# A change to a kernel

A Trainium2 kernel in Tile for eight cores. Each change is traced through the code before it is run; then its result is given, and at the end why.

## The inputs

From the reference program:

~~~python
kernel_name = 'mk_seq_preln_d1_jaxref_r4_21166e'
_drawn_inputs = setup_float32
def setup_float32(seed: int=0):
    np.random.seed(seed)
    _w = jnp.asarray
    def _L0_attn_setup():
        import jax, jax.numpy as jnp
        import numpy as np
        N_EMBED = 512
        N_HEAD = 16
        HEAD_DIM = N_EMBED // N_HEAD
        BATCH, SEQ = (2, 512)
        def _rotate_half(t):
            d = t.shape[-1] // 2
            x1, x2 = (t[..., :d], t[..., d:])
            return jnp.concatenate([-x2, x1], axis=-1)
        key = jax.random.key(0)
        k1, k2, k3 = jax.random.split(key, 3)
        x = jax.random.normal(k1, (BATCH, SEQ, N_EMBED), dtype=jnp.float32)
        w_attn = jax.random.normal(k2, (N_EMBED, (N_HEAD + 2) * HEAD_DIM), dtype=jnp.float32) * N_EMBED ** (-0.5)
        w_out = jax.random.normal(k3, (N_EMBED, N_EMBED), dtype=jnp.float32) * N_EMBED ** (-0.5)
        return {'x': x, 'w_attn': w_attn, 'w_out': w_out}
    _L0_attn_in = _L0_attn_setup()
    def _L0_ffn_setup():
        import jax, jax.numpy as jnp
        import numpy as np
        SEQ, BS, D, F, E = (256, 2, 512, 512, 8)
        key = jax.random.key(0)
        ks = jax.random.split(key, 8)
        s = 0.02
        return {'hidden_states': jax.random.normal(ks[0], (SEQ, BS, D), jnp.float32), 'router_w': jax.random.normal(ks[1], (D, E), jnp.float32) * s, 'gate_w': jax.random.normal(ks[2], (E, D, F), jnp.float32) * s, 'up_w': jax.random.normal(ks[3], (E, D, F), jnp.float32) * s, 'down_w': jax.random.normal(ks[4], (E, F, D), jnp.float32) * s, 'shared_gate_w': jax.random.normal(ks[5], (D, F), jnp.float32) * s, 'shared_up_w': jax.random.normal(ks[6], (D, F), jnp.float32) * s, 'shared_down_w': jax.random.normal(ks[7], (F, D), jnp.float32) * s}
    _L0_ffn_in = _L0_ffn_setup()
    _d = {'L0_attn_x': _L0_attn_in['x'], 'L0_attn_w_attn': _L0_attn_in['w_attn'], 'L0_attn_w_out': _L0_attn_in['w_out'], 'L0_ffn_router_w': _L0_ffn_in['router_w'], 'L0_ffn_gate_w': _L0_ffn_in['gate_w'], 'L0_ffn_up_w': _L0_ffn_in['up_w'], 'L0_ffn_down_w': _L0_ffn_in['down_w'], 'L0_ffn_shared_gate_w': _L0_ffn_in['shared_gate_w'], 'L0_ffn_shared_up_w': _L0_ffn_in['shared_up_w'], 'L0_ffn_shared_down_w': _L0_ffn_in['shared_down_w']}
    _x0 = _d['L0_attn_x']
    _d['L0_attn_x'] = jax.random.normal(jax.random.fold_in(jax.random.key(0), 1), (8, 512, 512), dtype=_x0.dtype)
    del _x0
    return _d
def setup_float32(seed=0):
    import zlib
    import numpy as np
    out = dict(_drawn_inputs(seed))
    spreads = {}
    factors = {'L0_ffn_router_w': 2.862,
     'L0_ffn_gate_w': 2.704,
     'L0_ffn_up_w': 2.676,
     'L0_ffn_down_w': 2.676}
    for name, (base, spread) in spreads.items():
        noise = np.random.default_rng([zlib.crc32(name.encode()), seed]).standard_normal(out[name].shape)
        drawn = base * np.exp(spread * noise) if base else spread * noise
        out[name] = jnp.asarray(drawn.astype(out[name].dtype))
    for name, factor in factors.items():
        out[name] = (out[name] * factor).astype(out[name].dtype)
    return out
def setup_inputs():
    return {k: jnp.asarray(v).astype(jnp.bfloat16) for k, v in setup_float32(0).items()}
~~~

## The kernel

This version passes the check below. Parts that the changes do not touch are left out, as marked.

~~~python
import contextlib
import ml_dtypes
import numpy as np
import concourse.bass as bass
import concourse.tile as tile
from concourse import mybir
from concourse.libnrt import PhysicalAddress, get_dma_mask_from_physical, logical_to_physical_core_id
BF = mybir.dt.bfloat16
F32 = mybir.dt.float32
I32 = mybir.dt.int32
I16 = mybir.dt.int16
ACT = mybir.ActivationFunctionType
ALU = mybir.AluOpType
AX = mybir.AxisListType
ENG = mybir.EngineType
# ... lines 16 to 24 stand in the diff
EPS = 1e-5
ROUNDS = (512 + CAP - 1) // CAP
BIG = 4096.0
def input_shard_spec():
    return {"L0_attn_x": (("core_a", "core_b", "hbm"), None, None)}
def _consts():
    bf = ml_dtypes.bfloat16
    pos = (10000.0 ** ((-2.0 * np.arange(0, HD, 2, dtype=np.float32) - 1.0) / HD)).astype(np.float32)
    ang = np.arange(512, dtype=np.float32)[:, None] * pos[None, :]
    cos, sin = np.cos(ang).T, np.sin(ang).T
    cosT = np.tile(cos, (8, 1))
    sinT = np.tile(np.concatenate([-sin, sin], 0), (4, 1))
    trig = np.concatenate([cosT, sinT], 1).astype(np.float32)
    ident = np.eye(128)
    tri = np.triu(np.ones((128, 128)), 1)
    ones = np.ones((128, 128))
    sel = np.zeros((128, 5, 32))
# ... lines 42 to 45 left out
    msk = np.zeros((128, 128))
    msk[:, [0, 1, 32, 33]] = 1.0
    base = np.tile(CAP * np.arange(8.0) / 128, (128, 1))
    mats = np.concatenate([ident, tri, ones, sel.reshape(128, 160), msk, base], axis=1).astype(bf)
    w8 = np.tile(np.tile(8.0 - np.arange(8), 4)[None, :], (128, 1))
    part = np.arange(128.0)[:, None] + 128 * np.arange(8.0)[None, :]
# ... lines 52 to 58 stand in the diff
    nc = tc.nc
    x = ins["L0_attn_x"]
    out = outs[0]
    trigc, matsc, f32c, slotc = _consts()
    trig_d = nc.inline_tensor(trigc, name="trigc")
    mats_d = nc.inline_tensor(matsc, name="matsc")
    f32_d = nc.inline_tensor(f32c, name="f32c")
    slot_d = nc.inline_tensor(slotc, name="slotc")
    with tc.tile_pool(name="const", bufs=1) as cp, tc.tile_pool(name="wts", bufs=1) as wp, tc.tile_pool(name="keep", bufs=1) as kp:
        hx = cp.tile([128, 8, 512], BF, name="hx")
        x_sb, hs = hx[:, 0:4, :], hx[:, 4:8, :]
        mt = cp.tile([128, matsc.shape[1]], BF, name="mt")
        fc32 = cp.tile([128, f32c.shape[1]], F32, name="fc32")
        sl16 = cp.tile([128, NSLOT], I16, name="sl16")
        wo = wp.tile([128, 4, 512], BF, name="wo")
        wr = wp.tile([128, 4, 8], BF, name="wr")
        wsg, wsu, wsd = (wp.tile([128, 4, 512], BF, name=n) for n in ("wsg", "wsu", "wsd"))
        weg, weu, wed = ([wp.tile([128, 4, 512], BF, name=f"{n}{e}") for e in range(m)] for n, m in (("weg", NE), ("weu", NE), ("wed", EARLY)))
        ident, tri, ones = (mt[:, 128 * i : 128 * (i + 1)] for i in range(3))
        sel = mt[:, 384:544].rearrange("p (c m) -> p c m", m=32)
        msk = mt[:, 544:672]
        base128 = mt[:, 672:680]
        ident32 = fc32[:, 0:128]
        w8 = fc32[:, 128:160].rearrange("p (t e) -> p t e", e=8)
        partid = fc32[:, 160:168]
# ... lines 84 to 97 stand in the diff
        slotrow = rrow[:].bitcast(I16)[:, 0:512]
        flag = kp.tile([1, 1], F32, name="flag")
        bad = kp.tile([1, 1], I32, name="bad")
# ... lines 101 to 106 stand in the diff
        xg = kp.tile([128, 4, NSLOT], BF, name="xg")
        def outproj(tb, pw):
            tsl = slice(tb * 128, tb * 128 + 128)
            for c in range(4):
                nc.tensor.matmul(pw, lhsT=attnT[:, c, tsl], rhs=wo[:, c, :], start=c == 0, stop=False)
            nc.tensor.matmul(pw, lhsT=ident, rhs=x_sb[:, tb, :], start=False, stop=True)
        def ln2_stats(pw, sp):
# ... lines 114 to 116 left out
            nc.vector.bn_stats(out=st[:], in_=pw)
            nc.vector.bn_aggr(out=mv[:], in_=st[:])
            nc.vector.tensor_scalar(out=rs[:], in0=mv[:, 1:2], scalar1=EPS, scalar2=None, op0=ALU.add)
            nc.gpsimd.tensor_tensor(out=rs[:], in0=rs[:], in1=mhalf4[:, 0:1], op=ALU.pow)
            return mv, rs
        def ln2_shift(mv, rs, sp):
            nm = sp.tile([128, 1], F32, name="nm")
            nc.gpsimd.tensor_scalar(out=nm[:], in0=mv[:, 0:1], scalar1=rs[:], scalar2=-1.0, op0=ALU.mult, op1=ALU.mult)
            return nm
        def ln2_norm(src, mv, rs, sp):
            n2f = sp.tile([128, 512], F32, name="t1")
            nc.vector.tensor_scalar(out=n2f[:], in0=src, scalar1=mv[:, 0:1], scalar2=rs[:], op0=ALU.subtract, op1=ALU.mult)
            return n2f
        def ln2(tb, pw, sp):
            mv, rs = ln2_stats(pw, sp)
            nc.vector.tensor_copy(out=x1[:, tb, :], in_=pw)
            n2f = ln2_norm(x1[:, tb, :], mv, rs, sp)
            nc.gpsimd.tensor_copy(out=n2[:, 0, tb, :], in_=n2f[:])
            nc.gpsimd.tensor_tensor(out=n2[:, 1, tb, :], in0=n2f[:], in1=n2[:, 0, tb, :], op=ALU.subtract)
        def transp(tb, hl, pt, act):
            for dc in range(4):
                nc.tensor.transpose(pt[:, dc, :], n2[:, hl, tb, dc * 128 : (dc + 1) * 128], ident)
            if act:
                nc.scalar.copy(out=n2T[:, hl, :, tb * 128 : tb * 128 + 128], in_=pt[:])
            else:
                nc.vector.tensor_copy(out=n2T[:, hl, :, tb * 128 : tb * 128 + 128], in_=pt[:])
        def shared_gu_mm(qh, fc, p, parts=(0, 1)):
            hsl = slice(qh * 256, qh * 256 + 256)
            for i in parts:
# ... lines 146 to 166 stand in the diff
        def route_a(pl, sp, ties):
            mxl = sp.tile([128, 4], F32, name="mxl", bufs=1)
            nc.vector.reduce_max(out=mxl[:], in_=pl[:], axis=AX.X)
            nc.scalar.activation(out=sc[:], in_=mxl[:], func=ACT.Tanh, scale=0.5)
            mxb = mxl[:].unsqueeze(2).broadcast_to([128, 4, 8])
            if ties:
                eq = sp.tile([128, 4, 8], F32, name="eq", bufs=1)
                nc.vector.tensor_tensor(out=eq[:], in0=pl[:], in1=mxb, op=ALU.is_equal)
                nc.vector.tensor_tensor(out=eq[:], in0=eq[:], in1=w8, op=ALU.mult)
                em = sp.tile([128, 4], F32, name="em", bufs=1)
                nc.vector.reduce_max(out=em[:], in_=eq[:], axis=AX.X)
                nc.vector.tensor_tensor(out=oh[:], in0=em[:].unsqueeze(2).broadcast_to([128, 4, 8]), in1=w8, op=ALU.is_equal)
# ... lines 179 to 184 stand in the diff
                    nc.tensor.matmul(ppos[:, tb, :], lhsT=ones, rhs=base128, start=True, stop=False)
                for t2 in range(tb):
                    nc.tensor.matmul(ppos[:, tb, :], lhsT=ones, rhs=oh[:, t2, :], start=t2 == 0 and not base, stop=False)
                nc.tensor.matmul(ppos[:, tb, :], lhsT=tri, rhs=oh[:, tb, :], start=tb == 0 and not base, stop=True)
        def slots_fast(ppos, sp):
            t1 = sp.tile([128, 4, 8], F32, name="rt1", bufs=1)
            nc.vector.tensor_tensor(out=t1[:], in0=ppos[:], in1=oh[:], op=ALU.mult)
# ... lines 192 to 205 stand in the diff
                nc.scalar.activation(out=xs[:, tb, :], in_=n2[:, 0, tb, :], func=ACT.Copy, scale=sc[:, tb : tb + 1])
        def build_g():
            for h in range(2):
# ... lines 209 to 246 stand in the diff
                nc.sync.dma_start(out=t[:], in_=ins[f"L0_ffn_shared_{k}_w"][:, :].rearrange("(c p) n -> p c n", p=128))
            nc.sync.dma_start(out=wr[:], in_=ins["L0_ffn_router_w"][:, :].rearrange("(c p) n -> p c n", p=128))
            nc.sync.dma_start(out=sl16[:], in_=slot_d[:, :])
            for e in range(NE):
                for t, k in ((weg, "gate"), (weu, "up")):
                    nc.sync.dma_start(out=t[e][:], in_=ins[f"L0_ffn_{k}_w"][e, :, :].rearrange("(c p) n -> p c n", p=128))
            for e in range(EARLY):
                nc.sync.dma_start(out=wed[e][:], in_=ins["L0_ffn_down_w"][e, :, :].rearrange("(c p) n -> p c n", p=128))
        with tc.tile_pool(name="att", bufs=1) as ap, tc.tile_pool(name="fr", bufs=2) as sp, contextlib.ExitStack() as stack:
            stack.enter_context(tc.manual_schedule())
            pp = stack.enter_context(tc.tile_pool(name="attp", bufs=1, space=PSUM))
            ring = stack.enter_context(contextlib.ExitStack())
            pr = ring.enter_context(tc.tile_pool(name="ringp", bufs=3, space=PSUM))
            def ps_tile():
                return pr.tile([128, 2, 512], F32, name="ps")
            wa = ap.tile([128, 4, 576], BF, name="wa")
            trig = ap.tile([128, 1024], F32, name="trig")
            xv = x[0, :, :].rearrange("(t p) d -> p t d", p=128)
# ... lines 265 to 270 left out
            nc.sync.dma_start(out=fc32[:], in_=f32_d[:, :])
            nc.sync.dma_start(out=trig[:], in_=trig_d[:, :])
            load_rest()
# ... lines 274 to 279 stand in the diff
                pw = ps_tile()
                nc.tensor.matmul(pw[:, 0, :], lhsT=wu[:, 0:128], rhs=wu[:], start=True, stop=True)
            xT = ap.tile([128, 4, 512], BF, name="xT")
            wk4 = ap.tile([128, 2, 4, 128], BF, name="wk4")
            c4 = ap.tile([128, 576], BF, name="c4")
            ck4 = ap.tile([128, 2, 128], BF, name="ck4")
            m4 = ap.tile([128, 512], BF, name="m4")
# ... lines 287 to 290 left out
            mm4 = ap.tile([128, 4, 128], BF, name="mm4")
            nc.vector.memset(mm4[:], 0.0)
            for tb in range(4):
                pt = pr.tile([128, 4, 128], BF, name="ps")
                for dc in range(4):
                    nc.tensor.transpose(pt[:, dc, :], x_sb[:, tb, dc * 128 : (dc + 1) * 128], ident)
                nc.scalar.copy(out=xT[:, :, tb * 128 : (tb + 1) * 128], in_=pt[:])
# ... lines 298 to 300 left out
            nc.vector.tensor_scalar(out=mm4[:, :, 0], in0=mv4[:, :, 0], scalar1=-1.0, scalar2=None, op0=ALU.mult)
            nc.vector.scalar_tensor_tensor(out=mm4[:, :, 1], in0=mv4[:, :, 0], scalar=-1.0, in1=mm4[:, :, 0], op0=ALU.mult, op1=ALU.subtract)
            nc.vector.tensor_copy(out=mm4[:, :, 32:34], in_=mm4[:, :, 0:2])
            nc.gpsimd.tensor_copy(out=wk4[:, 0, :, :].rearrange("p c (r d) -> p c r d", r=4), in_=wa[:, :, 512:544].unsqueeze(2).broadcast_to([128, 4, 4, 32]))
# ... lines 305 to 314 left out
            for j, sl in ((1, slice(512, 576)), (0, slice(0, 512))):
                pc = ps_tile()[:, 0, 0 : sl.stop - sl.start]
# ... lines 317 to 337 left out
                p = pp.tile([128, 512], F32, name="pm")
                proj(c, 0, p[:, 0:256], qh * 256, 256)
                return p[:, 0:256]
            def rope_el(c, qh, p):
                sl = slice(qh * 256, qh * 256 + 256)
                t1 = sp.tile([128, 512], F32, name="t1")
                t2 = sp.tile([128, 512], F32, name="t2")
# ... lines 345 to 358 left out
            t1 = sp.tile([128, 512], F32, name="t1")
            t2 = sp.tile([128, 512], F32, name="t2")
            H = (slice(0, 256), slice(256, 512))
            u1 = sp.tile([128, 512], F32, name="t1")
            u2 = sp.tile([128, 512], F32, name="t2")
# ... lines 364 to 387 left out
            def scores(u):
                qh, c, kp = u
# ... lines 390 to 438 left out
            def post_out(tb):
                pw = pp.tile([128, 512], F32, name="pm")
# ... lines 441 to 448 left out
                p = pp.tile([128, 512], F32, name="pm")[:].bitcast(BF).rearrange("p (a c n) -> p a c n", a=2, c=4)
# ... lines 450 to 453 left out
            def shared_gu(qh, fc):
                p = pp.tile([128, 2, 256], F32, name="pm")
                shared_gu_mm(qh, fc, p)
                shared_gu_act(qh, fc, p, sp)
            for i, c, qh in ((0, 1, 0), (1, 2, 0), (3, 3, 0), (4, 0, 1), (5, 1, 1), (7, 2, 1), (8, 3, 1)):
                at(i, lambda c=c, qh=qh: rope(c, qh))
# ... lines 460 to 465 left out
            at(13, lambda: check_max(pp.tile([128, 512], F32, name="pm")[:]))
# ... lines 467 to 469 left out
            units = [(qh, c, kp) for qh in range(2) for c in range(4) for kp in range(2)]
            for i, u in enumerate(units):
# ... lines 472 to 477 left out
                for f in fill.get(i, ()):
                    f()
                if 0 < i <= 8 and i % 2 == 0:
# ... lines 481 to 486 stand in the diff
            bank = [pq.tile([128, 512], F32, name=f"b{i}")[:] for i in range(6)]
            bank += [pp.tile([128, 512], F32, name=n)[:] for n in ("pm", "pzo")]
            pair = [b.rearrange("p (a n) -> p a n", a=2) for b in bank]
            half = [b.bitcast(BF)[:, 0:512].rearrange("p (c n) -> p c n", c=4) for b in bank]
            small = [b[:, 0:32].rearrange("p (t e) -> p t e", e=8) for b in bank]
            shared_gu_mm(0, 0, pair[0])
            pv_tr(1, 3, (0,), True)
            pv_tr(1, 3, (1,))
            shared_gu_act(0, 0, pair[0], sp)
            outproj(2, bank[4])
            s2 = ln2_stats(bank[4], sp)
            d2 = ln2_shift(*s2, sp)
            outproj(3, bank[5])
            s3 = ln2_stats(bank[5], sp)
            d3 = ln2_shift(*s3, sp)
            shared_gu_mm(0, 1, pair[1])
            shared_gu_mm(0, 2, pair[2])
            pl = small[6]
            logits(pl, 0)
            logits(pl, 1)
            f2 = ln2_norm(bank[4], *s2, sp)
            nc.scalar.activation(out=n2[:, 0, 2, :], in_=bank[4], func=ACT.Identity, scale=s2[1][:], bias=d2[:])
            nc.gpsimd.tensor_tensor(out=n2[:, 1, 2, :], in0=f2[:], in1=n2[:, 0, 2, :], op=ALU.subtract)
            f3 = ln2_norm(bank[5], *s3, sp)
            nc.scalar.activation(out=n2[:, 0, 3, :], in_=bank[5], func=ACT.Identity, scale=s3[1][:], bias=d3[:])
            nc.vector.tensor_tensor(out=n2[:, 1, 3, :], in0=f3[:], in1=n2[:, 0, 3, :], op=ALU.subtract)
            transp(2, 0, half[0], True)
            shared_gu_mm(0, 3, pair[3], (0,))
            transp(3, 0, half[7], True)
# ... lines 516 to 528 stand in the diff
                shared_gu_act(0, fc, pair[fc], sp, ths[fc - 1])
            for tb in (2, 3):
# ... lines 531 to 592 stand in the diff
            def arm_root(arm):
                lo = arm.logical - arm.logical % 8
                return [PhysicalAddress.from_phys(logical_to_physical_core_id(lo + r, arm.node_id_4), node_id=arm.node_id_4) for r in range(8)]
            def finish(cc):
                for arm in tc.SwitchCoreId([ENG.Pool, ENG.SP], n=256):
                    me = arm.logical % 8
                    peers = arm_root(arm)
                    root = peers[0]
                    if me:
                        for k, (dh, tb) in enumerate(chunks):
                            dsl = slice(dh * 256, dh * 256 + 256)
                            cc.remote_dma(rv[:, me - 1, tb, dsl], ob[:, tb, dsl], remote_sem=cc.sems[k], pid=root.pnc, routing_id=root.rid, dma_engine_mask=get_dma_mask_from_physical(arm.pa.phys, root.phys))
                    else:
                        cc.wait_entry_barrier(synchronizes=[rv[:]])
                        inc = sum(get_dma_mask_from_physical(p.phys, root.phys).bit_count() for p in peers[1:])
                        for k, (dh, tb) in enumerate(chunks):
# ... lines 609 to 624 stand in the diff
            with tc.collective(replica_groups=groups, shared_outs=[rv[:]], sems=len(chunks)) as cc:
                with tc.If(bv > 0, preferred_fallthrough_block=False) as cmp:
                    with tc.tile_pool(name="slows", bufs=1) as sp, tc.tile_pool(name="slowp", bufs=2, space=PSUM) as pp:
                        for c in range(4):
                            for h in range(4):
                                r = slice(h * 32, h * 32 + 32)
                                for qb in range(4):
                                    qsl = slice(qb * 128, qb * 128 + 128)
                                    p1 = pp.tile([128, 512], F32, name="pm")
                                    nc.tensor.matmul(p1[:], lhsT=qk[r, c, qsl], rhs=qk[r, 4, :], start=True, stop=True, tile_position=(h * 32, 0))
                                    m = sp.tile([128, 1], F32, name="m")
# ... lines 636 to 652 stand in the diff
                                        nc.tensor.matmul(po[r, :], lhsT=vt[:, kb, 0:32], rhs=ptS[:, kb, :], start=kb == 0, stop=kb == 3, tile_position=(0, h * 32))
                                    nc.vector.tensor_copy(out=attnT[r, c, qsl], in_=po[r, :])
                        for tb in range(4):
                            pw = pp.tile([128, 512], F32, name="pm")
                            outproj(tb, pw[:])
                            ln2(tb, pw[:], sp)
                            for hl in range(2):
                                transp(tb, hl, pp.tile([128, 4, 128], BF, name="pm"), False)
                        for qh in range(2):
                            for fc in range(4):
# ... lines 663 to 672 stand in the diff
                        route_a(pl, sp, True)
                        ppos = pp.tile([128, 4, 8], F32, name="ptt")
# ... lines 675 to 701 stand in the diff
~~~

## The check

Each version is built for the chip and then run in the instruction-level simulator with its race detector on. The run must end, and the outputs must be finite and agree with the reference within bounds. A version can fail by a data race, a semaphore race, a deadlock, NaN or inf, wrong values, a read of memory that it has not written, or a refusal by the build. The simulator fills memory that was never written with NaN and refuses most reads of bytes that still belong to an earlier tile. Tile gives a tile its slot at its first write; tiles of one tag take their slots in the order in which the code first writes them, while other ready work may be reordered; a deadlock over slots is found when the kernel is built. The race detector takes semaphore waits and drains, with what follows from them, as order. Queue order serves between TensorE's matmuls and transposes, except in the row-tile case below; on another engine it does not order a compute instruction's write after an earlier compute instruction's read, whatever the distance. It also counts as data races, when nothing orders them, two engines on one PSUM bank and 32-partition quadrant, reads included; two matmuls from different row tiles of one tiling mode into one bank and quadrant; and two Pool instructions in which different Q7 cores both read or both write the same 16 partitions, the cores being counted from each operand's start partition. A wait on an engine's compute instruction covers its earlier compute instructions. Most reads of SBUF or PSUM bytes last written under another tensor's name are refused, padding included.

## Change 1, to the kernel above

~~~diff
--- before.py
+++ after.py
@@ -16,9 +16,8 @@
 PSUM = bass.MemoryType.PSUM
 HD = 32
 NE = 8
-CAP = 96
+CAP = 128
 NSLOT = NE * CAP
-NK = NSLOT // 128
 EARLY = 1
 SCALE = HD ** -0.5
 SAFE = 70.0
@@ -52,7 +51,7 @@
     ab = np.zeros((128, 2))
     ab[[0, 2], 0] = ab[[1, 3], 1] = 1.0
     base = np.tile(np.tile(CAP * np.arange(8.0), 4)[None, :], (128, 1))
-    f32 = np.concatenate([ident, w8, part, ab, np.full((128, 4), EPS), np.full((128, 4), -0.5), base], axis=1).astype(np.float32)
+    f32 = np.concatenate([ident, w8, part, ab, np.full((128, 4), EPS), np.full((128, 4), -0.5), base, np.ones((128, 8))], axis=1).astype(np.float32)
     slots = np.tile(np.arange(NSLOT)[None, :], (128, 1)).astype(np.int16)
     return trig, mats, f32, slots
 def kernel(tc, ins, outs):
@@ -84,14 +83,15 @@
         mA, mB = fc32[:, 168:169], fc32[:, 169:170]
         eps4, mhalf4 = fc32[:, 170:174], fc32[:, 174:178]
         base = fc32[:, 178:210].rearrange("p (t e) -> p t e", e=8)
+        ones8 = fc32[:, 210:218]
         x1 = cp.tile([128, 4, 512], F32, name="x1")
         n2 = cp.tile([128, 2, 4, 512], BF, name="n2")
         n2T = cp.tile([128, 2, 4, 512], BF, name="n2T")
         ob, xs = n2[:, 0, :, :], n2[:, 1, :, :]
-        y = n2T[:].rearrange("p a b n -> p (a b) n")[:, 0:NK, :]
+        y = n2T[:, 0, :, :]
         qa = kp.tile([128, 9, 512], BF, name="qa")
         qk, attnT = qa[:, 0:5, :], qa[:, 5:9, :]
-        S = qa[:, 0:NK, :]
+        S, yT = qa[:, 0:4, :], qa[:].rearrange("p a n -> p (a n)")[:, 2048:4608].rearrange("p (a n) -> p a n", a=4)
         vt = kp.tile([128, 4, 33], BF, name="vt")
         rstd = kp.tile([128, 4], F32, name="rstd")
         rrow = kp.tile([128, 512], F32, name="rrow")
@@ -101,6 +101,10 @@
         sc = kp.tile([128, 4], F32, name="sc")
         slot = kp.tile([128, 4], F32, name="slot")
         rk = kp.tile([128, 4, 8], F32, name="rk")
+        first = kp.tile([128, 9], F32, name="first")
+        nums = kp.tile([1, 16], I32, name="nums")
+        dense = kp.tile([128, 2, 4], BF, name="dense")
+        ohw = kp.tile([128, 4, 8], BF, name="ohw")
         oh = kp.tile([128, 4, 8], BF, name="oh")
         G = kp.tile([128, 4, NSLOT], BF, name="G")
         he = G[:].rearrange("p a n -> p (a n)").rearrange("p (e f s) -> p e f s", e=NE, f=4)
@@ -146,21 +150,16 @@
                 w = (wsg, wsu)[i]
                 for dc in range(4):
                     nc.tensor.matmul(p[:, i, :], lhsT=w[:, dc, fc * 128 : (fc + 1) * 128], rhs=n2T[:, 0, dc, hsl], start=dc == 0, stop=dc == 3)
-        def shared_gu_tanh(p, sp):
-            th = sp.tile([128, 256], F32, name="th")
-            nc.scalar.activation(out=th[:], in_=p[:, 0, :], func=ACT.Tanh, scale=0.5)
-            return th
-        def shared_gu_act(qh, fc, p, sp, th=None):
-            hsl = slice(qh * 256, qh * 256 + 256)
-            th = th or shared_gu_tanh(p, sp)
-            ga = sp.tile([128, 256], F32, name="ga")
-            nc.vector.scalar_tensor_tensor(out=ga[:], in0=th[:], scalar=1.0, in1=p[:, 0, :], op0=ALU.add, op1=ALU.mult)
-            nc.vector.scalar_tensor_tensor(out=hs[:, fc, hsl], in0=ga[:], scalar=0.5, in1=p[:, 1, :], op0=ALU.mult, op1=ALU.mult)
-        def shared_down(tb, dsl, pd, start=True):
+        def shared_gu_silu(p, sp):
+            g = sp.tile([128, 256], F32, name="g")
+            nc.scalar.activation(out=g[:], in_=p[:, 0, :], func=ACT.Silu)
+            return g
+        def shared_gu_act(qh, fc, p, sp, g=None):
+            g = g or shared_gu_silu(p, sp)
+            nc.vector.tensor_tensor(out=hs[:, fc, qh * 256 : qh * 256 + 256], in0=g[:], in1=p[:, 1, :], op=ALU.mult)
+        def shared_down(tb, dsl, pd):
             for fc in range(4):
-                nc.tensor.matmul(pd, lhsT=hs[:, fc, tb * 128 : tb * 128 + 128], rhs=wsd[:, fc, dsl], start=start and fc == 0, stop=fc == 3)
-        def shared_add(tb, dsl, pd):
-            nc.vector.tensor_tensor(out=x1[:, tb, dsl], in0=pd, in1=x1[:, tb, dsl], op=ALU.add)
+                nc.tensor.matmul(pd, lhsT=hs[:, fc, tb * 128 : tb * 128 + 128], rhs=wsd[:, fc, dsl], start=fc == 0, stop=False)
         def logits(pl, tb):
             for i in range(8):
                 nc.tensor.matmul(pl[:, tb, :], lhsT=n2T[:, i // 4, i % 4, tb * 128 : (tb + 1) * 128], rhs=wr[:, i % 4, :], start=i == 0, stop=i == 7)
@@ -179,6 +178,9 @@
             else:
                 nc.vector.tensor_tensor(out=oh[:], in0=pl[:], in1=mxb, op=ALU.is_equal)
             nc.vector.tensor_scalar(out=sc[:], in0=sc[:], scalar1=0.5, scalar2=0.5, op0=ALU.mult, op1=ALU.add)
+        def counts(pc, oh):
+            for tb in range(4):
+                nc.tensor.matmul(pc, lhsT=ones, rhs=oh[:, tb, :], start=tb == 0, stop=tb == 3)
         def ranks(ppos, base):
             for tb in range(4):
                 if base:
@@ -192,14 +194,30 @@
             nc.vector.reduce_sum(out=slot[:], in_=t1[:], axis=AX.X)
         def slots_of(r, sp):
             t1 = sp.tile([128, 4, 8], F32, name="rt1", bufs=1)
-            t2 = sp.tile([128, 4, 8], F32, name="rt2", bufs=1)
-            nc.vector.tensor_scalar(out=t1[:], in0=r[:], scalar1=float(CAP), scalar2=BIG, op0=ALU.is_ge, op1=ALU.mult)
-            nc.vector.tensor_scalar(out=t2[:], in0=r[:], scalar1=0.0, scalar2=BIG, op0=ALU.is_lt, op1=ALU.mult)
-            nc.vector.tensor_tensor(out=t1[:], in0=t1[:], in1=t2[:], op=ALU.add)
-            nc.vector.tensor_tensor(out=t1[:], in0=t1[:], in1=base, op=ALU.add)
-            nc.vector.tensor_tensor(out=t1[:], in0=t1[:], in1=r[:], op=ALU.add)
-            nc.vector.tensor_tensor(out=t1[:], in0=t1[:], in1=oh[:], op=ALU.mult)
+            t2 = sp.tile([128, 4], F32, name="rt2", bufs=1)
+            nc.vector.tensor_scalar(out=t1[:], in0=r[:], scalar1=0.0, scalar2=None, op0=ALU.is_ge)
+            nc.vector.tensor_tensor(out=ohw[:], in0=t1[:], in1=oh[:], op=ALU.mult)
+            nc.vector.tensor_scalar(out=t1[:], in0=r[:], scalar1=float(CAP), scalar2=None, op0=ALU.is_lt)
+            nc.vector.tensor_tensor(out=ohw[:], in0=t1[:], in1=ohw[:], op=ALU.mult)
+            nc.vector.tensor_tensor(out=t1[:], in0=base, in1=r[:], op=ALU.add)
+            nc.vector.tensor_tensor(out=t1[:], in0=t1[:], in1=ohw[:], op=ALU.mult)
             nc.vector.reduce_sum(out=slot[:], in_=t1[:], axis=AX.X)
+            nc.vector.reduce_sum(out=t2[:], in_=ohw[:], axis=AX.X)
+            nc.vector.tensor_scalar(out=t2[:], in0=t2[:], scalar1=-BIG, scalar2=BIG, op0=ALU.mult, op1=ALU.add)
+            nc.vector.tensor_tensor(out=slot[:], in0=slot[:], in1=t2[:], op=ALU.add)
+        def firsts(pc):
+            nc.vector.tensor_tensor_scan(out=first[:, 1:9], data0=ones8, data1=pc, initial=0.0, op0=ALU.mult, op1=ALU.add)
+            nc.vector.tensor_scalar(out=nums[:, 8:16], in0=first[0:1, 0:8], scalar1=512.0, scalar2=None, op0=ALU.min)
+        def dense_slots(oh, sp):
+            t1 = sp.tile([128, 4, 8], F32, name="rt3", bufs=1)
+            t2 = sp.tile([128, 8], F32, name="rt4", bufs=1)
+            t3 = sp.tile([128, 4], F32, name="rt5", bufs=1)
+            nc.vector.tensor_tensor(out=t2[:], in0=first[:, 0:8], in1=base[:, 0, :], op=ALU.subtract)
+            nc.vector.tensor_tensor(out=t1[:], in0=t2[:].unsqueeze(1).broadcast_to([128, 4, 8]), in1=oh[:], op=ALU.mult)
+            nc.vector.reduce_sum(out=t3[:], in_=t1[:], axis=AX.X)
+            nc.vector.tensor_tensor(out=t3[:], in0=t3[:], in1=slot[:], op=ALU.add)
+            nc.vector.tensor_copy(out=dense[:, 0, :], in_=t3[:])
+            nc.vector.tensor_tensor(out=dense[:, 1, :], in0=t3[:], in1=dense[:, 0, :], op=ALU.subtract)
         def make_xs():
             nc.gpsimd.tensor_scalar(out=xs[:, 3, :], in0=n2[:, 0, 3, :], scalar1=sc[:, 3:4], scalar2=None, op0=ALU.mult)
             for tb in range(3):
@@ -209,38 +227,32 @@
                 hsl = slice(h * NSLOT // 2, (h + 1) * NSLOT // 2)
                 for tb in range(4):
                     nc.vector.tensor_scalar(out=G[:, tb, hsl], in0=sl16[:, hsl], scalar1=slot[:, tb : tb + 1], scalar2=None, op0=ALU.is_equal)
-        def gather(bank, halves=(0, 1)):
+        def shaped(ap, e, dyn):
+            return ap.shape_from_register(nc.tensor.shape_register(e)) if dyn else ap
+        def gather(bank, halves=(0, 1), dyn=False):
             for half in halves:
-                hsl = slice(half * NSLOT // 2, (half + 1) * NSLOT // 2)
                 for dc in range(4):
-                    pg = bank(half * 4 + dc)[:, 0 : NSLOT // 2]
-                    for tb in range(4):
-                        nc.tensor.matmul(pg, lhsT=xs[:, tb, dc * 128 : (dc + 1) * 128], rhs=G[:, tb, hsl], start=tb == 0, stop=tb == 3)
-                    nc.scalar.copy(out=xg[:, dc, hsl], in_=pg)
+                    pg = bank(half * 4 + dc)
+                    for e in range(half * 4, half * 4 + 4):
+                        for tb in range(4):
+                            nc.tensor.matmul(shaped(pg[:, e % 4 * CAP : e % 4 * CAP + CAP], e, dyn), lhsT=xs[:, tb, dc * 128 : (dc + 1) * 128], rhs=shaped(G[:, tb, e * CAP : e * CAP + CAP], e, dyn), start=tb == 0, stop=tb == 3)
+                    (nc.scalar.copy if dc % 2 == 0 else nc.vector.tensor_copy)(out=xg[:, dc, half * 512 : half * 512 + 512], in_=pg)
         def slot_rows(prow):
             for tb in range(4):
-                nc.tensor.matmul(prow[:, tb, :], lhsT=slot[:, tb : tb + 1].broadcast_to([128, 128]), rhs=ident32, start=True, stop=True)
+                for i in range(2):
+                    nc.tensor.matmul(prow[:, tb, :], lhsT=dense[:, i, tb : tb + 1].broadcast_to([128, 128]), rhs=ident, start=i == 0, stop=i == 1)
             nc.scalar.copy(out=slotrow, in_=prow.rearrange("p a b -> p (a b)"))
         def build_s():
-            for k in range(NK):
+            for k in range(4):
                 nc.vector.tensor_scalar(out=S[:, k, :], in0=slotrow, scalar1=partid[:, k : k + 1], scalar2=None, op0=ALU.is_equal)
-        def overflow(ppos, sp):
-            t1 = sp.tile([128, 4, 8], F32, name="rt2", bufs=1)
-            obf = sp.tile([128, 4, 8], BF, name="obf", bufs=1)
-            nc.vector.tensor_tensor(out=t1[:], in0=ppos[:], in1=base, op=ALU.subtract)
-            nc.vector.scalar_tensor_tensor(out=obf[:], in0=t1[:], scalar=float(CAP), in1=oh[:], op0=ALU.is_ge, op1=ALU.mult)
-            return obf
-        def trouble_mm(obf, po1):
-            for i in range(4):
-                nc.tensor.matmul(po1[:, 0:8], lhsT=ones[:, 0:1], rhs=obf[:, i, :], start=i == 0, stop=i == 3)
-            for i in range(4):
-                nc.tensor.matmul(po1[:, 8:16], lhsT=ones[:, 0:1], rhs=oh[:, i, :], start=i == 0, stop=i == 3)
-        def trouble(sp, po1):
-            om = sp.tile([1, 2], F32, name="om", bufs=1)
-            nc.vector.reduce_sum(out=om[:], in_=po1.rearrange("p (a e) -> p a e", a=2), axis=AX.X)
-            nc.vector.scalar_tensor_tensor(out=om[:, 0:1], in0=om[:, 1:2], scalar=-512.0, in1=om[:, 0:1], op0=ALU.add, op1=ALU.add)
-            nc.vector.tensor_tensor(out=om[:, 0:1], in0=om[:, 0:1], in1=flag[:], op=ALU.add)
-            nc.vector.tensor_scalar(out=bad[:], in0=om[:, 0:1], scalar1=0.5, scalar2=None, op0=ALU.is_gt)
+        def trouble(pc, sp):
+            om = sp.tile([1, 1], F32, name="om", bufs=1)
+            nc.vector.reduce_max(out=om[:], in_=pc[0:1, :], axis=AX.X)
+            nc.vector.scalar_tensor_tensor(out=om[:], in0=om[:], scalar=float(CAP), in1=flag[:], op0=ALU.is_gt, op1=ALU.add)
+            nc.vector.scalar_tensor_tensor(out=om[:], in0=first[0:1, 8:9], scalar=512.0, in1=om[:], op0=ALU.is_gt, op1=ALU.add)
+            nc.vector.tensor_scalar(out=bad[:], in0=om[:], scalar1=0.5, scalar2=None, op0=ALU.is_gt)
+        def load_nums(o, engine):
+            return nc.values_load_multi_w_load_instructions(nums[0:1, o : o + 8], engines=[engine], min_val=0, max_val=512, skip_runtime_bounds_check_because="clamped when written")[1]
         def load_rest():
             nc.sync.dma_start(out=wo[:], in_=ins["L0_attn_w_out"][:, :].rearrange("(c p) n -> p c n", p=128))
             for t, k in ((wsg, "gate"), (wsu, "up"), (wsd, "down")):
@@ -274,6 +286,7 @@
             wu = ap.tile([128, 512], BF, name="wu")
             nc.vector.memset(wu[:], 0.0)
             nc.gpsimd.memset(vt[:, :, 32:33], 1.0)
+            nc.gpsimd.memset(first[:, 0:1], 0.0)
             wue = ap.tile([128, 1], BF, name="wue")
             nc.scalar.activation(out=wue[:], in_=wu[:, 0:1], func=ACT.Exp)
             for _ in range(7):
@@ -481,6 +494,8 @@
                     pv(*units[i - 1][0:2])
                 if 1 < i <= 8 and i % 2:
                     pv_tr(*units[i - 2][0:2], (0, 1))
+            wus = ap.tile([128, 1], BF, name="wus")
+            nc.scalar.activation(out=wus[:], in_=wue[:], func=ACT.Silu)
             pv(1, 3)
             ring.close()
             pq = stack.enter_context(tc.tile_pool(name="postp", bufs=1, space=PSUM))
@@ -516,13 +531,15 @@
             shared_gu_mm(0, 3, pair[3], (1,))
             transp(2, 1, half[0], True)
             transp(3, 1, half[7], False)
-            ths = [shared_gu_tanh(pair[fc], sp) for fc in (1, 2)]
+            ths = [shared_gu_silu(pair[fc], sp) for fc in (1, 2)]
             logits(pl, 2)
             logits(pl, 3)
             route_a(pl, sp, False)
             make_xs()
-            ppos = small[6]
+            ppos, pc = small[6], bank[6][:, 64:72]
+            counts(pc, oh)
             ranks(ppos, True)
+            nc.vector.tensor_scalar(out=nums[:, 0:8], in0=pc[0:1, :], scalar1=1.0, scalar2=float(CAP), op0=ALU.max, op1=ALU.min)
             slots_fast(ppos, sp)
             build_g()
             for fc in (1, 2):
@@ -531,62 +548,67 @@
                 nc.scalar.copy(out=x1[:, tb, :], in_=bank[2 + tb])
             shared_gu_mm(1, 0, pair[0])
             shared_gu_mm(1, 1, pair[7])
-            obf = overflow(ppos, sp)
-            gather(lambda k: bank[4 + k % 2], (0,))
+            num = load_nums(0, ENG.PE)
+            for e in (0, 4):
+                nc.tensor.move_shape([nc.tensor.shape_register(e + i) for i in range(4)], [[(1, num[e + i])] for i in range(4)])
+            gather(lambda k: bank[4 + k % 2], (0,), True)
+            firsts(pc)
             shared_gu_act(0, 3, pair[3], sp)
             shared_gu_act(1, 0, pair[0], sp)
             shared_gu_act(1, 1, pair[7], sp)
-            gather(lambda k: bank[4 + k % 2], (1,))
-            trouble_mm(obf, bank[6][0:1, 64:80])
+            gather(lambda k: bank[4 + k % 2], (1,), True)
+            dense_slots(oh, sp)
             check_flag(bank[6][:, 128:256])
-            trouble(sp, bank[6][0:1, 64:80])
+            trouble(pc, sp)
             shared_gu_mm(1, 2, pair[1])
             shared_gu_mm(1, 3, pair[2])
             for fc in (2, 3):
                 shared_gu_act(1, fc, pair[fc - 1], sp)
             slot_rows(bank[7].rearrange("p (a b) -> p a b", a=4))
-            for tb in range(4):
-                b = (0, 3, 4, 5)[tb]
-                shared_down(tb, slice(0, 256), bank[b][:, 0:256])
-                shared_add(tb, slice(0, 256), bank[b][:, 0:256])
         with tc.tile_pool(name="moe", bufs=1) as mp:
             rv = mp.tile([128, 7, 4, 512], BF, name="rv")
             for e in range(EARLY, NE):
                 wed.append(mp.tile([128, 4, 512], BF, name=f"wed{e}"))
                 nc.sync.dma_start(out=wed[e][:], in_=ins["L0_ffn_down_w"][e, :, :].rearrange("(c p) n -> p c n", p=128))
-            def gate_up(sp, pp):
+            def gate_up(sp, pp, dyn):
                 for e in range(NE):
-                    esl = slice(e * CAP, (e + 1) * CAP)
                     pgu = []
                     for w, n in ((weg, "pg"), (weu, "pu")):
                         p = pp.tile([128, 4, CAP], F32, name=n, bufs=2)
                         for fc in range(4):
                             for dc in range(4):
-                                nc.tensor.matmul(p[:, fc, :], lhsT=w[e][:, dc, fc * 128 : (fc + 1) * 128], rhs=xg[:, dc, esl], start=dc == 0, stop=dc == 3)
+                                nc.tensor.matmul(shaped(p[:, fc, :], e, dyn), lhsT=w[e][:, dc, fc * 128 : (fc + 1) * 128], rhs=shaped(xg[:, dc, e * CAP : e * CAP + CAP], e, dyn), start=dc == 0, stop=dc == 3)
                         pgu.append(p)
-                    th = sp.tile([128, 4, CAP], F32, name="th")
-                    nc.scalar.activation(out=th[:], in_=pgu[0][:], func=ACT.Tanh, scale=0.5)
-                    ga = sp.tile([128, 4, CAP], F32, name="ga")
-                    nc.vector.scalar_tensor_tensor(out=ga[:], in0=th[:], scalar=1.0, in1=pgu[0][:], op0=ALU.add, op1=ALU.mult)
-                    nc.vector.scalar_tensor_tensor(out=he[:, e, :, :], in0=ga[:], scalar=0.5, in1=pgu[1][:], op0=ALU.mult, op1=ALU.mult)
-            def down(dh, pp):
-                dsl = slice(dh * 256, dh * 256 + 256)
-                for k2 in range(NK // 2):
-                    py = pp.tile([128, 2, 256], F32, name="py", bufs=2)
+                    g = sp.tile([128, 4, CAP], BF, name="g")
+                    nc.scalar.activation(out=g[:], in_=pgu[0][:], func=ACT.Silu)
+                    nc.vector.tensor_tensor(out=he[:, e, :, :], in0=g[:], in1=pgu[1][:], op=ALU.mult)
+            def down(dh, pp, start, dyn):
+                for e in range(NE):
+                    py = pp.tile([128, 2, CAP], F32, name="py", bufs=2)
                     for i in range(2):
+                        d = (2 * dh + i) * 128
                         for fc in range(4):
-                            for j in range(4):
-                                e, o = divmod((2 * k2 + i) * 128 + 32 * j, CAP)
-                                nc.tensor.matmul(py[32 * j : 32 * j + 32, i, :], lhsT=he[:, e, fc, o : o + 32], rhs=wed[e][:, fc, dsl], start=fc == 0, stop=fc == 3, tile_position=(0, 32 * j), skip_group_check=True)
-                    nc.scalar.copy(out=y[:, 2 * k2 : 2 * k2 + 2, dsl], in_=py[:])
-            def combine(dh, tb, dst, pp, shared):
+                            nc.tensor.matmul(shaped(py[:, i, :], e, dyn), lhsT=wed[e][:, fc, d : d + 128], rhs=shaped(he[:, e, fc, :], e, dyn), start=fc == 0, stop=fc == 3)
+                    nc.scalar.copy(out=yT[:, 2 * dh : 2 * dh + 2, bass.ds(start[e], CAP)], in_=py[:])
+            def turn(dh, pp):
+                for h in range(2):
+                    pt = pp.tile([128, 2, 2, 128], BF, name=("pg", "pu")[h], bufs=2)
+                    for k in range(2):
+                        for i in range(2):
+                            nc.tensor.transpose(pt[:, k, i, :], yT[:, 2 * dh + i, (2 * h + k) * 128 : (2 * h + k + 1) * 128], ident)
+                    (nc.scalar.copy if h else nc.vector.tensor_copy)(out=y[:, 2 * h : 2 * h + 2, dh * 256 : dh * 256 + 256], in_=pt[:].rearrange("p k i n -> p k (i n)"))
+            def combine_a(dh, tb, pp):
+                pa = pp.tile([128, 256], F32, name="pa", bufs=2)
+                shared_down(tb, slice(dh * 256, dh * 256 + 256), pa[:])
+                return pa
+            def combine_b(dh, tb, dst, pp, pa=None):
                 dsl = slice(dh * 256, dh * 256 + 256)
                 tsl = slice(tb * 128, (tb + 1) * 128)
-                pa = pp.tile([128, 256], F32, name="pa", bufs=2)
-                for k in range(NK):
-                    nc.tensor.matmul(pa[:], lhsT=S[:, k, tsl], rhs=y[:, k, dsl], start=k == 0, stop=not shared and k == NK - 1)
-                if shared:
-                    shared_down(tb, dsl, pa[:], False)
+                new = pa is None
+                if new:
+                    pa = pp.tile([128, 256], F32, name="pa", bufs=2)
+                for k in range(4):
+                    nc.tensor.matmul(pa[:], lhsT=S[:, k, tsl], rhs=y[:, k, dsl], start=new and k == 0, stop=k == 3)
                 nc.vector.tensor_tensor(out=dst[:, tb, dsl], in0=pa[:], in1=x1[:, tb, dsl], op=ALU.add)
             groups = [list(range(8))]
             chunks = [(dh, tb) for dh in range(2) for tb in range(4)]
@@ -609,16 +631,20 @@
                             dsl = slice(dh * 256, dh * 256 + 256)
                             cc.wait_inc(cc.sems[k], inc, acquire=[rv[:, :, tb, dsl]])
                             nc.sync.dma_start(out=out[1:8, tb * 128 : (tb + 1) * 128, dsl].rearrange("r p d -> p r d"), in_=rv[:, :, tb, dsl])
-            def experts(rows):
+            def experts(dyn):
                 with tc.tile_pool(name="exs", bufs=2) as sp, tc.tile_pool(name="exp", bufs=1, space=PSUM) as pp:
-                    gate_up(sp, pp)
-                    if rows:
+                    start = load_nums(8, ENG.Activation)
+                    gate_up(sp, pp, dyn)
+                    if not dyn:
                         slot_rows(pp.tile([128, 4, 128], F32, name="pa", bufs=2)[:])
                     build_s()
                     for dh in range(2):
-                        down(dh, pp)
+                        down(dh, pp, start, dyn)
+                        pas = [combine_a(dh, tb, pp) for tb in range(2)]
+                        turn(dh, pp)
                         for tb in range(4):
-                            combine(dh, tb, ob, pp, dh == 1)
+                            pa = pas[tb] if tb < 2 else combine_a(dh, tb, pp)
+                            combine_b(dh, tb, ob, pp, pa)
                             dsl = slice(dh * 256, dh * 256 + 256)
                             nc.scalar.dma_start(out=out[0, tb * 128 : (tb + 1) * 128, dsl], in_=ob[:, tb, dsl])
             bv = nc.values_load(bad[0:1, 0:1], min_val=0, max_val=1)
@@ -636,17 +662,17 @@
                                     nc.vector.reduce_max(out=m[:], in_=p1[:], axis=AX.X)
                                     nm = sp.tile([128, 1], F32, name="nm")
                                     nc.vector.tensor_scalar(out=nm[:], in0=m[:], scalar1=-SCALE, scalar2=None, op0=ALU.mult)
-                                    pe = sp.tile([128, 512], F32, name="t1")
+                                    pe = G[:, 0, :].bitcast(F32)
                                     z = sp.tile([128, 1], F32, name="z")
                                     nc.scalar.activation(out=pe[:], in_=p1[:], func=ACT.Exp, scale=SCALE, bias=nm[:], accum_out=z[:])
                                     rzz = sp.tile([128, 1], F32, name="rzz")
                                     nc.vector.reciprocal(out=rzz[:], in_=z[:])
-                                    pb = sp.tile([128, 512], BF, name="pb")
+                                    pb = G[:, 1, 0:512]
                                     nc.vector.tensor_scalar(out=pb[:], in0=pe[:], scalar1=rzz[:], scalar2=None, op0=ALU.mult)
                                     pt = pp.tile([128, 4, 128], BF, name="ptt")
                                     for kb in range(4):
                                         nc.tensor.transpose(pt[:, kb, :], pb[:, kb * 128 : (kb + 1) * 128], ident)
-                                    ptS = sp.tile([128, 4, 128], BF, name="ptS")
+                                    ptS = G[:, 1, 512:1024].rearrange("p (a n) -> p a n", a=4)
                                     nc.vector.tensor_copy(out=ptS[:], in_=pt[:])
                                     po = pp.tile([128, 128], F32, name="po")
                                     for kb in range(4):
@@ -663,10 +689,6 @@
                                 p = pp.tile([128, 2, 256], F32, name="pm")
                                 shared_gu_mm(qh, fc, p)
                                 shared_gu_act(qh, fc, p, sp)
-                        for tb in range(4):
-                            pw = pp.tile([128, 512], F32, name="pm")
-                            shared_down(tb, slice(0, 256), pw[:, 0:256])
-                            shared_add(tb, slice(0, 256), pw[:, 0:256])
                         pl = pp.tile([128, 4, 8], F32, name="ptt")
                         for tb in range(4):
                             logits(pl, tb)
@@ -675,27 +697,34 @@
                         ranks(ppos, False)
                         nc.vector.tensor_copy(out=rk[:], in_=ppos[:])
                         make_xs()
+                    def route_round(sp, pp):
+                        slots_of(rk, sp)
+                        build_g()
+                        pc = pp.tile([128, 8], F32, name="pc")
+                        counts(pc[:], ohw)
+                        firsts(pc[:])
+                        dense_slots(ohw, sp)
+                        gather(lambda k: pp.tile([128, 512], F32, name="pa", bufs=2)[:])
                     with tc.For_i(0, ROUNDS - 1, 1):
                         nc.vector.tensor_scalar(out=rk[:], in0=rk[:], scalar1=-float(CAP), scalar2=None, op0=ALU.add)
-                        with tc.tile_pool(name="ovs", bufs=1) as sp, tc.tile_pool(name="ovp", bufs=1, space=PSUM) as pp:
-                            slots_of(rk, sp)
-                            build_g()
-                            prow = pp.tile([128, 4, 128], F32, name="pa", bufs=2)
-                            slot_rows(prow[:])
+                        with tc.tile_pool(name="ovs", bufs=1) as sp:
+                            with tc.tile_pool(name="rop", bufs=1, space=PSUM) as pr:
+                                route_round(sp, pr)
+                                slot_rows(pr.tile([128, 4, 128], F32, name="pa", bufs=2)[:])
                             build_s()
-                            gather(lambda k: pp.tile([128, 512], F32, name="pg", bufs=2))
-                            gate_up(sp, pp)
-                            for dh in range(2):
-                                down(dh, pp)
-                                for tb in range(4):
-                                    combine(dh, tb, x1, pp, False)
+                            start = load_nums(8, ENG.Activation)
+                            with tc.tile_pool(name="ovp", bufs=1, space=PSUM) as pp:
+                                gate_up(sp, pp, False)
+                                for dh in range(2):
+                                    down(dh, pp, start, False)
+                                    turn(dh, pp)
+                                    for tb in range(4):
+                                        combine_b(dh, tb, x1, pp)
                     with tc.tile_pool(name="rss", bufs=1) as sp, tc.tile_pool(name="rsp", bufs=1, space=PSUM) as pp:
                         nc.vector.tensor_scalar(out=rk[:], in0=rk[:], scalar1=float(CAP * (ROUNDS - 1)), scalar2=None, op0=ALU.add)
-                        slots_of(rk, sp)
-                        build_g()
-                        gather(lambda k: pp.tile([128, 512], F32, name="pg", bufs=2))
+                        route_round(sp, pp)
+                    experts(False)
+                    finish(cc)
+                with cmp.Else():
                     experts(True)
                     finish(cc)
-                with cmp.Else():
-                    experts(False)
-                    finish(cc)
~~~

### Trace

1. Hunks in order.
- CAP 96 to 128, so NSLOT = 1024 and ROUNDS = 4; NK goes.
- fc32 gains eight columns of ones (`ones8`, 210:218).
- `y` becomes n2T[:, 0]; `S` is qa[:, 0:4]; `yT` is qa flat 2048:4608, 4 rows of 640.
- New kp tiles `first`, `nums`, `dense`, `ohw`.
- Tanh gating becomes Silu (tag "g"); `shared_down` loses its stop, and `shared_add` goes.
- New `counts`, `firsts`, `dense_slots`; `slots_of` is rewritten.
- `gather` runs per expert, with register shapes when dyn; `slot_rows` uses two bf16 parts; `trouble` reads pc; `overflow` and `trouble_mm` go.
- Added: a memset of first[:, 0:1], a Silu warm-up, `load_nums`, `move_shape`.
- `gate_up` and `down` take dyn; new `turn`, `combine_a`, `combine_b`; the slow path uses G as scratch, with new round pools.

2. Does SBUF still fit? Bytes per partition, padded to 32.
- hx 8192, mt 1376, fc32 896, sl16 2048, wo 4096, wr 64: 16672.
- Shared weights 12288, weg and weu 65536, wed0 4096: 98592.
- x1, n2, n2T 24576, qa 9216, vt 288, rstd 32, rrow 2048: 134752.
- flag, bad, sc, slot 128, rk 128, first 64, nums 64, dense 32, ohw 64, oh 64: 135296. G and xg 16384: 151680.
- rv 28672 and seven wed 28672: 209024.

The SBUF page of the Trainium skill gives about 208 KiB usable, so about 3,800 remain. "exs" needs 2 × 1024. "slows" needs about 128 + t1 2048 + 96 + g 1024 + 192 = 3488. "ovs" needs about 1376. The printed allocations fit.

3. PSUM banks. "exp" has pg, pu, py and pa with two slots each: pg is 4 × 128 × 4 = 2 KiB, so 8 banks. "ovp" is the same. "rop" and "rsp" have pc 1 and pa 2. `route_round` ends before "ovp" opens. All fit.

4. Does `counts` in bank 6 collide with `ranks`? `pc` is bank[6][:, 64:72] and `ppos` is columns 0:32. The counts group ends (`stop=tb == 3`) before ranks starts. A later start clears bits and not data, as the PSUM page of the Trainium skill states, so pc keeps its sums. The vector reads of pc and the PE writes of `check_flag` touch one tile, which Tile orders by bank.

5. `nums` values. `tensor_scalar(out=nums[:, 0:8], in0=pc[0:1, :], scalar1=1.0, scalar2=float(CAP), op0=ALU.max, op1=ALU.min)` gives 1 to 128. The PE loads only 0:8, written just above. Columns 8:16 come from `firsts`, before the ACT load in `experts`. first[:, 0:1] is set by the Pool memset and 1:9 by the scan, which has one PSUM input, data1.

6. Dynamic gather, trip half 0, dc 0: pg is bank 4. Expert 0 writes num[0] columns at 0, expert 1 num[1] columns at 128, and so on. Then `out=xg[:, dc, half * 512 : half * 512 + 512], in_=pg` reads all 512. Are the remaining columns owned? Bank 4 is the tile b4, and `outproj(2, bank[4])` wrote its 512 columns under that name. Bank 5 had `outproj(3, bank[5])`. The stale columns are finite and have the right name. The last trip, half 1, dc 3, again finds bank 5 filled. xg is therefore fully written and the gather closes.

7. The same question for `gate_up`, where the tile is new. `p = pp.tile([128, 4, CAP], F32, name=n, bufs=2)` belongs to pool "exp", opened after "postp" closed. Its only writer is `nc.tensor.matmul(shaped(p[:, fc, :], e, dyn), ...)`. The shape register for e came from `move_shape(... [[(1, num[e + i])] ...])`, so each fc row gets columns 0 to num[e] − 1.

Take e = 0 with about 64 tokens: row fc 0 has columns 0:64 written, 64:128 not; the same for fc 1 to 3. Then `nc.scalar.activation(out=g[:], in_=pgu[0][:], func=ACT.Silu)` reads 4 × 128 columns. No memset of p stands between. The bytes of columns 64:128 were last written under a "postp" bank, or "pm" or "pzo", since "exp" takes all eight banks.

8. Could every count be 128, making the write whole? One-hot counts sum to 512 over eight experts, a mean of 64; eight times 128 is 1024. At least four experts must have fewer. Even with four at 128, a later e comes up short. Pg slots rotate two at a time, so e = 2 reuses the slot of e = 0, where the leftover belongs to the earlier tile.

9. Does the run reach this branch? `with cmp.Else(): experts(True)` is taken when bad is 0: no count above 128, total not above 512, flag clear. Expected counts near 64 make that the usual branch on the eight cores. In the If branch dyn is False and p is written whole.

10. `tensor_tensor(out=he[:, e, :, :], in0=g[:], in1=pgu[1][:])` has the same hole on pu. `down` has it too: py is written over num[e] columns and `in_=py[:]` copies all 128. That garbage is later covered in yT by the next expert's columns: starts are cumulative, and 512 + 128 = 640 equals the row. So the values that matter would be right; the read itself is the problem.

11. Other places. Tag "g" holds two `ths` in two slots, with no third allocation between. `pas` fills two pa slots; tile 2 first writes after `combine_b` of tile 0 has read its own, so no cycle appears. `combine_b` adds S·y onto the shared sum with `start=new and k == 0`, and the bank is the tile's own. `slot_rows` splits the slot into a bf16 value and remainder, exact for these integers.

12. Weighing. Routing, space and accumulation close on printed lines. The one open fault is the full-width Silu read of `pg` after a register-shortened write, met at the first expert with fewer than 128 tokens, on every schedule of the fast branch. The leftover bytes carry an earlier tile's name, which the check refuses whether or not their values are finite. The remaining doubt is whether a register-shaped write is credited with the whole static range. The forecast is a refused read of another tile's data.

Verdict before the run: it reads memory that it has not written, or goes out of bounds (chance of passing: 23 in 100).

### Result

The version read memory that it had not written, or went out of bounds.

~~~text
concourse.bass_interp.WorkerFailure: Worker process crashed during simulation: 1 (exit code 1), 2 (exit code 1), 3 (exit code 1), 4 (exit code 1), 5 (exit code 1), 6 (exit code 1), 7 (exit code 1), 8 (exit code 1)
Worker 1 raised RuntimeError: Attempt to read data for psum tensor pg_7189 (id: 401) accessed memory that's potentially conflicting with
- pzo_1062 (line 503, id: 78)
(The other workers' errors are in this exception's `raised`, and on stderr.)
~~~

## Trying a fix

Step 7 found this fault: in the fast branch `pg_7189` is filled only to num[e] columns, while the Silu reads `pgu[0][:]`, whose remaining bytes are still those of `pzo_1062`. Steps 8 and 10 extend it to later tiles, to pu and to py.

~~~diff
--- before.py
+++ after.py
@@ -572,22 +572,24 @@
                 nc.sync.dma_start(out=wed[e][:], in_=ins["L0_ffn_down_w"][e, :, :].rearrange("(c p) n -> p c n", p=128))
             def gate_up(sp, pp, dyn):
+                pgu = []
                 for e in range(NE):
-                    pgu = []
                     for w, n in ((weg, "pg"), (weu, "pu")):
-                        p = pp.tile([128, 4, CAP], F32, name=n, bufs=2)
+                        p = pp.tile([128, 4, CAP], F32, name=n, bufs=2) if e < 2 else pgu[-4]
                         for fc in range(4):
                             for dc in range(4):
-                                nc.tensor.matmul(shaped(p[:, fc, :], e, dyn), lhsT=w[e][:, dc, fc * 128 : (fc + 1) * 128], rhs=shaped(xg[:, dc, e * CAP : e * CAP + CAP], e, dyn), start=dc == 0, stop=dc == 3)
+                                nc.tensor.matmul(shaped(p[:, fc, :], e, dyn and e > 1), lhsT=w[e][:, dc, fc * 128 : (fc + 1) * 128], rhs=shaped(xg[:, dc, e * CAP : e * CAP + CAP], e, dyn and e > 1), start=dc == 0, stop=dc == 3)
                         pgu.append(p)
                     g = sp.tile([128, 4, CAP], BF, name="g")
-                    nc.scalar.activation(out=g[:], in_=pgu[0][:], func=ACT.Silu)
-                    nc.vector.tensor_tensor(out=he[:, e, :, :], in0=g[:], in1=pgu[1][:], op=ALU.mult)
+                    nc.scalar.activation(out=g[:], in_=pgu[-2][:], func=ACT.Silu)
+                    nc.vector.tensor_tensor(out=he[:, e, :, :], in0=g[:], in1=pgu[-1][:], op=ALU.mult)
             def down(dh, pp, start, dyn):
+                pys = []
                 for e in range(NE):
-                    py = pp.tile([128, 2, CAP], F32, name="py", bufs=2)
+                    py = pp.tile([128, 2, CAP], F32, name="py", bufs=2) if e < 2 else pys[-2]
+                    pys.append(py)
                     for i in range(2):
                         d = (2 * dh + i) * 128
                         for fc in range(4):
-                            nc.tensor.matmul(shaped(py[:, i, :], e, dyn), lhsT=wed[e][:, fc, d : d + 128], rhs=shaped(he[:, e, fc, :], e, dyn), start=fc == 0, stop=fc == 3)
+                            nc.tensor.matmul(shaped(py[:, i, :], e, dyn and e > 1), lhsT=wed[e][:, fc, d : d + 128], rhs=shaped(he[:, e, fc, :], e, dyn and e > 1), start=fc == 0, stop=fc == 3)
                     nc.scalar.copy(out=yT[:, 2 * dh : 2 * dh + 2, bass.ds(start[e], CAP)], in_=py[:])
             def turn(dh, pp):
~~~

Experts 0 and 1 now fill two tiles of each tag at full width from `xg` and `he`, and later experts reuse those tiles, so leftovers are finite and carry the right name, as `b4` and `b5` do in the gather. Two slots per tag remain, and no space is added. The dynamic copies into `yT` and the later `turn` and `combine_b` have not been reached and may hide a fault. Passing is more likely than not. Chance of passing: 72 in 100.

The patched version passed the check.

The run confirms that the held tiles of `pg`, `pu` and `py` close the refused read and that nothing it hid fails. The patched version was not run on a chip. It quiets the check: the leftover columns reached no output before either, so the results are the same. It gives up the shortened matmuls of experts 0 and 1 in `gate_up` and `down`. The three tags were not tested apart.

## Why change 1 failed

The deciding rule is the check's: most reads of bytes last written under another tensor's name are refused, this activation's among them. Before the change the same full-width read was safe, because unshaped matmuls over the whole `esl` filled every column of `p`.

By the code only the checker objects. Stale `he` columns lie outside the shaped `rhs` in `down`. Stale `py` columns in `yT` are overwritten by the next expert's 128-column copy, and the last expert's land within 512:640, which `turn` does not read.

The trace in hindsight. Step 7 decided it, and step 9 chose the Else branch; only worker 1's error is printed, and it fits. Two slips do not touch the verdict. In step 8 the short expert need not be a later e: if the full ones come last, it is an earlier one. In step 11 the split into a bf16 value and remainder is made in `dense_slots`; `slot_rows` only adds the two parts. The SBUF sums recount to 209024 and about 3,800; the 96 bytes in "slows" rest partly on left-out tile lines, and the order around `check_flag` in step 4 on its left-out body. The result settles the doubt in step 12: the shaped write is not credited with its full static range. The failing run did not reach the holes on `pu` and `py` of step 10; the patched version keeps those full-width reads for experts 2 to 7, over tiles that experts 0 and 1 filled under the same names.

To carry over. When a change shortens a matmul's output by a runtime shape, check each later full-width read of that PSUM tile: who last wrote the remaining columns, and under which tensor's name, particularly where a new pool reuses the bank.
